# A change to a kernel

A Trainium2 kernel in raw Bass. Each change is traced through the code before it is run; then its result is given, and at the end why.

## The inputs

From the reference program:

~~~python
kernel_name = 'mk_decoder_postln_d2_seqx_r8_8a3c34'
~~~

The reference program's inputs, by name, type and shape:

~~~text
x: float32 [16, 128, 128]
ctx_2048: float32 [16, 128, 256]
mask_BxS2_fk1: float32 [16, 128]
L0_attn_norm_w: float32 [4, 128]
L0_attn_norm_b: float32 [4, 128]
L0_attn_in_proj_w: float32 [4, 512, 128]
L0_attn_conv_w: float32 [4, 256, 4]
L0_attn_conv_b: float32 [4, 256]
L0_attn_x_proj_w: float32 [4, 40, 256]
L0_attn_dt_proj_w: float32 [4, 256, 8]
L0_attn_dt_proj_b: float32 [4, 256]
L0_attn_A_log: float32 [4, 256, 16]
L0_attn_D: float32 [4, 256]
L0_attn_out_proj_w: float32 [4, 128, 256]
L0_attn_normf_w: float32 [128]
L0_attn_normf_b: float32 [128]
L0_xattn_W_src: float32 [256, 256]
L0_xattn_b_src: float32 [256]
L0_xattn_W_tgt: float32 [128, 128]
L0_xattn_b_tgt: float32 [128]
L0_xattn_W_out: float32 [128, 256]
L0_xattn_b_out: float32 [128]
L0_ffn_wqkv: float32 [2, 128, 1536]
L0_ffn_q_scale: float32 [2, 64]
L0_ffn_k_scale: float32 [2, 64]
L0_ffn_wo: float32 [2, 512, 128]
L0_ffn_ln_g: float32 [2, 128]
L0_ffn_ln_b: float32 [2, 128]
L0_ffn_w1: float32 [2, 128, 682]
L0_ffn_b1: float32 [2, 682]
L0_ffn_w2: float32 [2, 341, 128]
L0_ffn_b2: float32 [2, 128]
L1_attn_w_attn: float32 [384, 128]
L1_attn_b_attn: float32 [384]
L1_attn_w_proj: float32 [128, 128]
L1_attn_b_proj: float32 [128]
L1_xattn_Wq: float32 [128, 1024]
L1_xattn_Wkv: float32 [256, 2048]
L1_xattn_null_kv: float32 [2, 64]
L1_xattn_Wout: float32 [1024, 128]
L1_xattn_ln_scale: float32 [128]
L1_xattn_ln_bias: float32 [128]
L1_ffn_ln_g: float32 [128]
L1_ffn_ln_b: float32 [128]
L1_ffn_w1: float32 [512, 128]
L1_ffn_w2: float32 [128, 512]
~~~

## The kernel

This version passes the check below. Parts that the changes do not touch are left out, as marked.

~~~python
from contextlib import ExitStack
import numpy as np
import concourse.bass as bass
from concourse import mybir
ALU = mybir.AluOpType
ACT = mybir.ActivationFunctionType
F32 = mybir.dt.float32
BF16 = mybir.dt.bfloat16
U16 = mybir.dt.uint16
U32 = mybir.dt.uint32
AX = mybir.AxisListType
P = 128
NB = 16
T = 128
C = 128
BANK = 512
QB = 4
QT = QB * T
# ... lines 19 to 21 left out
MD = 256
MC = MD // P
DS = 16
DR = 8
XPM = 2 * DS + DR
M_IN = 0
M_XP = M_IN + 2 * MD
M_DT = M_XP + MC * XPM
M_CB = M_DT + MD
M_DB = M_CB + MC
M_NW = M_DB + MC
M_NB = M_NW + 1
# ... lines 34 to 39 left out
def quadratic():
    quad = 1.0 / 3 - 3.0 / 8 * TINY
    root = quad ** 0.5
    shift = (-0.5 + 9.0 / 64 * TINY ** 2) / (2 * root)
    return root, shift, 1.0 - TINY ** 3 / 128 - shift ** 2
# ... lines 45 to 48 left out
    def sb(self, name, shape, dt=F32):
        return self.ctx.enter_context(self.nc.sbuf_tensor(f"{self.tag}_{name}", shape, dt))
# ... lines 51 to 67 left out
def ln_stats(dve, chain, tiles, stats, mv, mv_ready):
    for j, t in enumerate(tiles):
        last = dve.bn_stats(stats[:, j, :], t)
    chain.link(last)
    for j in range(len(tiles)):
        last = dve.bn_aggr(mv[:, j, :], stats[:, j, :])
    last.then_inc(mv_ready, 1)
# ... lines 75 to 79 left out
def ln_apply(dve, srcs, outs, mv, rstd):
    for j, (s, o) in enumerate(zip(srcs, outs)):
        last = dve.tensor_scalar(o, s, mv[:, j, 0:1], rstd[:, j:j + 1], ALU.subtract, ALU.mult)
    return last
class Weights:
    def __init__(self, nc, ctx, tag, w_dram, rows_dram=None):
        self.tag, self.w_dram, self.rows_dram = tag, w_dram, rows_dram
        self.W = ctx.enter_context(nc.sbuf_tensor(tag + "_W", [P, w_dram.shape[1]], F32))
# ... lines 88 to 96 left out
def load_constants(nc, k, x, cst):
    with ExitStack() as ctx:
# ... lines 99 to 101 left out
        with nc.Block() as block:
            @block.sync
            def _(sp):
                sp.dma_start(k["X"][:, :, :], x).then_inc(loaded, 16)
                sp.dma_start(k["ident"][:, :], cst["mats"][:, 0:P]).then_inc(loaded, 16)
# ... lines 107 to 109 left out
            def _(dve):
                dve.memset(k["neghalf"][:, :], -0.5).then_inc(cast, 1)
                dve.memset(k["vertex"][:, :], quadratic()[1]).then_inc(cast, 1)
                dve.memset(k["tiny"][:, :], TINY).then_inc(cast, 1)
                dve.wait_ge(loaded, 64)
                dve.tensor_copy(k["identb"][:, :], k["ident"][:, :]).then_inc(cast, 1)
# ... lines 116 to 118 left out
def mamba_phase(nc, k, w_dram, taps_dram, next_weights):
    R, ident, neghalf = k["R"], k["ident"], k["neghalf"]
    NQ = NB // QB
    NK = MC * DS
    LAG = 3
    PROJECT_AT = LAG + 8
    OUT_AT = LAG + 10
    SLOTS = 4
    STEPS = 2 * MC
    NC = DS // 2
    H_SLOTS = 6
    rows_dram = nc.dram_tensor("m_rows_dram", [2, 2 * DS, QT], F32)
    with ExitStack() as ctx:
# ... lines 132 to 135 left out
        hT = s.sb("hT", [P, QB, T + 3])
        taps = s.sb("taps", [P, MC, 4, P])
        convw = s.sb("convw", [P, MC, 4, P])
        v = s.sb("v", [XPM, QT])
        ab = s.sb("ab", [P, MC, QT])
        rl = s.sb("rl", [P, MC, QT])
        se = s.sb("se", [P, MC, QT])
        small = s.sb("small", [P, MC, QT])
        center = s.sb("center", [P, QB])
        zs = s.sb("zs", [P, 3, MC, QT])
        u = s.sb("u", [P, 3, MC, QT])
        dt = s.sb("dt", [P, 2, MC, QT])
        dtu1 = s.sb("dtu1", [P, 2, QT])
        dBu1 = s.sb("dBu1", [P, 4, QT])
# ... lines 150 to 155 stand in the diff
        stats = s.sb("stats", [P, QB, 6])
        mv = s.sb("mv", [P, QB, 2])
        rstd = s.sb("rstd", [P, QB])
        ps = s.banks()
# ... lines 160 to 170 stand in the diff
        cols = lambda lay, a, n: Wp[:, lay, a:a + n]
        inw = [cols(lay, M_IN, 2 * MD) for lay in range(2)]
        xpw = [cols(lay, M_XP, MC * XPM).rearrange("p (k c) -> p k c", k=MC) for lay in range(2)]
        dtw = [cols(lay, M_DT, MD) for lay in range(2)]
        al = [cols(lay, M_AL, MC * DS).rearrange("p (k c) -> p k c", k=MC) for lay in range(2)]
        outw = Ws[:, M_OUT - M_WP:M_OUT - M_WP + MC * C].rearrange("p (k c) -> p k c", k=MC)
        tokens = lambda t: t.rearrange("p (b t) -> p b t", b=QB)
# ... lines 178 to 191 stand in the diff
            eng.wait_ge(q["a_done"], n)
            return ring_bank(n)
        held = [None]
        layer_slot = lambda j: (j + 1) // NQ % 2
        def ahead_tensor(pe, ar, w, i, j, to, three):
            if w == "turn":
                pe.wait_ge(q["xn_ready"], j + 1)
                bank = ar.fill(pe)
                for b in range(QB):
# ... lines 201 to 207 stand in the diff
                if tap == 0:
                    held[0] = ar.fill(pe)
# ... lines 210 to 249 stand in the diff
                act.activation(se[:, i, :], ab[:, i, :], ACT.Exp, scale=-1.0).then_inc(q["se_ready"], 1)
# ... lines 251 to 258 stand in the diff
                if j >= 1:
                    act.wait_ge(q["dA0_ready"], DS * j)
                    act.wait_ge(q["dA1_ready"], DS * j)
                act.activation(dt[:, to, i, :], se[:, i, :], ACT.Ln, bias=1.0).then_inc(q["log_ready"], 1)
            elif w == "apply":
                act.wait_ge(q["center_ready"], j + 1)
                for b in range(QB):
                    ins = act.activation(xn[:, b, :], R[:, quad * QB + b, :], ACT.Identity, bias=center[:, b:b + 1], scale=rstd[:, b:b + 1])
                ins.then_inc(q["xn_ready"], 1)
        def ahead_pool(pool, w, i, j, to, three):
            if w == "convw":
                pool.wait_ge(q["w_loaded"], 32 * max((j + 1) // NQ, 1))
                by_tap = inw[layer_slot(j)][:, 0:MD].rearrange("p (c e) -> p c e", c=MC).unsqueeze(2)
                pool.tensor_tensor(convw[:, :, :, :], taps[:, :, :, :], bc(by_tap, [P, MC, 4, P]), ALU.mult).then_inc(q["convw_ready"], 1)
            elif w == "rstd":
# ... lines 274 to 280 stand in the diff
            if w == "stats":
                ln_stats(dve, ch, tiles, stats, mv, q["mv_ready"])
            elif w == "center":
                dve.wait_ge(q["rstd_ready"], j + 1)
                dve.wait_ge(q["mv_ready"], j + 1)
                for b in range(QB):
                    ins = dve.tensor_scalar(center[:, b:b + 1], mv[:, b, 0:1], rstd[:, b:b + 1], -1.0, ALU.mult, ALU.mult)
# ... lines 288 to 306 stand in the diff
        in_order = [w for turn in sorted(AHEAD) for w in AHEAD[turn]]
        def decay(act, layer):
            if layer:
                act.wait_ge(q["w_loaded"], 32 * layer)
            count = max(layer, 1)
            act.activation(A[:, layer % 2, :, :], al[layer % 2], ACT.Exp).then_inc(q["exp_neg"], 1)
            act.wait_ge(q["exp_neg"], count)
            act.mul(A[:, layer % 2, :, :], A[:, layer % 2, :, :], -1.0).then_inc(q["A_ready"], 1)
        def load_ahead(sp, layer):
            sp.dma_start(Wp[:, layer % 2, :], w_dram[bass.ds(layer, 1), :, 0:M_WP].rearrange("l p w -> (l p) w")).then_inc(q["w_loaded"], 16)
            sp.dma_start(taps[:, :, :, :], taps_dram[bass.ds(layer, 1), :, :, :].rearrange("l c k e -> (l c) k e").partition_broadcast(P)).then_inc(q["w_loaded"], 16)
        def load_rows(sp, chunk, half):
            pair = 2 * (chunk % (DS // 2))
            src = rows_dram[half, :, :].rearrange("(k n) t -> k n t", k=2)[:, pair:pair + 2, :].rearrange("k n t -> k (n t)")
            sp.dma_start(rows[:, chunk % SLOTS, :, :], src.partition_broadcast(P)).then_inc(rows_in[chunk % SLOTS], 16)
        def rows_there(eng, g):
            chunk = g // STEPS
            if chunk >= 2:
# ... lines 325 to 334 stand in the diff
            END = QUADS * NK
            schedule = {}
            for j in range(ahead):
                for turn in sorted(AHEAD):
# ... lines 339 to 347 stand in the diff
                    def load_late(layer):
                        sp.dma_start(Ws[:, :], w_dram[bass.ds(layer, 1), :, M_WP:M_W].rearrange("l p w -> (l p) w")).then_inc(q["ws_loaded"], 16)
                    load_late(0)
                    for chunk in range(2, QUADS * NC):
                        f, m = divmod(chunk, NC)
# ... lines 353 to 359 stand in the diff
                            sp.wait_ge(q["a_used"], projected(f - 1))
                            load_late(layer)
                        if quad == 1 and m == 0 and layer == ML - 1:
                            next_weights.start(sp)
                        if chunk >= SLOTS:
# ... lines 365 to 371 stand in the diff
                    sp.wait_ge(q["ws_loaded"], 16 * ML)
                @block.vector
                def _(dve):
                    ch = Chain(dve, q["dve_step"])
                    def input_term(g):
                        f, i = divmod(g, NK)
                        if i % STEPS == 0:
                            rows_there(dve, g)
                        if i == 0 and f >= 1:
                            dve.wait_ge(q["dtu0_ready"], f)
                        if g >= MC:
                            dve.wait_ge(q["scan_done"], g - MC + 1)
# ... lines 384 to 390 stand in the diff
                    def output(f, c):
                        if f % NQ == 0 and c == 0:
                            dve.wait_ge(q["ws_loaded"], 16 * (f // NQ + 1))
                        dve.wait_ge(q["acc_done"], NK * (f + 1) - MC + c + 1)
                        dve.scalar_tensor_tensor(ps[:, c, :], u[:, f % 3, c, :], Ws[:, M_D - M_WP + c:M_D - M_WP + c + 1], ps[:, c, :], ALU.mult, ALU.add).then_inc(q["skipped"], 1)
                    def gate(f, c):
                        dve.wait_ge(q["skipped"], MC * f + c + 1)
                        dve.tensor_tensor(y[:, c, :], ps[:, c, :], zs[:, f % 3, c, :], ALU.mult).then_inc(q["y_ready"], 1)
                    input_term(0)
                    for g in range(END + OUT_AT + 1):
                        f, i = g // NK - 1, g % NK
                        if f >= 0 and i == LAG + 1:
                            output(f, 0)
                            output(f, 1)
                            gate(f, 0)
                            gate(f, 1)
                        if f >= 0 and i == OUT_AT:
                            dve.wait_ge(q["a_used"], projected(f) - 1)
                            dve.wait_ge(q["a_done"], projected(f))
                            tiles = R[:, f % NQ * QB:(f % NQ + 1) * QB, :]
                            out = ring_bank(projected(f)).rearrange("p (b c) -> p b c", b=QB)
                            dve.tensor_tensor(tiles, out, tiles, ALU.add).then_inc(q["a_used"], 1)
                        if g + 1 < END and (g + 1) % MC == 0:
                            input_term(g + 1)
                        if g < END:
                            scan(g)
                        for w, i, j in prepared(g):
                            if w == "stats" and j >= NQ - 1:
                                dve.wait_ge(q["a_used"], projected(j + 1 - NQ))
                            ahead_vector(dve, ch, w, i, j, (j + 1) % 2, (j + 1) % 3, (j + 1) % NQ)
                @block.gpsimd
                def _(pool):
                    def input_term(g):
# ... lines 424 to 429 stand in the diff
                            pool.wait_ge(q["scan_done"], g - 4 * MC + 1)
                        pool.tensor_tensor(term_of(g), dtu1[:, f % 2, :], row_of(g, 0), ALU.mult).then_inc(q["dbu1_done"], 1)
                    for g in range(1, 1 + 2 * MC, MC):
                        input_term(g)
                    for g in range(END):
                        pool.wait_ge(q["scan_done"], g + 1)
                        if g % STEPS == 0:
                            rows_there(pool, g)
                        if g >= 6:
                            pool.wait_ge(q["acc_done"], g - 5)
                        pool.tensor_tensor(hc[:, g % 6, :], h[:, g % H_SLOTS, :], row_of(g, 1), ALU.mult).then_inc(q["hc_done"], 1)
                        if g % MC == 0 and g + 5 < END:
                            input_term(g + 5)
                        for w, i, j in prepared(g):
# ... lines 444 to 446 left out
                def _(act):
                    def decays(g):
                        f, i = divmod(g, NK)
                        if f and i == 0 and f % NQ == 0:
                            act.wait_ge(q["A_ready"], f // NQ)
                        if i < MC and f >= 1:
                            act.wait_ge(q["dt_ready"], MC * (f - 1) + i + 1)
# ... lines 454 to 467 stand in the diff
                            ahead_scalar(act, w, i, j, (j + 1) % 2, (j + 1) % 3, (j + 1) % NQ)
                @block.tensor
                def _(pe):
                    ar = Ring(ps, RING_BANKS, q["a_done"], q["a_used"])
                    def summed(g):
                        f, i = divmod(g, NK)
                        pe.wait_ge(q["hc_done"], g + 1)
                        if f >= 1 and i < MC:
                            pe.wait_ge(q["y_ready"], MC * (f - 1) + i + 1)
                        pe.matmul(ps[:, g % MC, :], ident[:, :], hc[:, g % 6, :], start=(i < MC), stop=(i >= NK - MC)).then_inc(q["acc_done"], 1)
                    def project(f):
                        if f % NQ == 0:
                            pe.wait_ge(q["ws_loaded"], 16 * (f // NQ + 1))
                        pe.wait_ge(q["y_ready"], MC * (f + 1))
                        bank = ar.fill(pe)
                        for b in range(QB):
# ... lines 484 to 492 stand in the diff
                            if w == "in" and j % NQ == NQ - 1 and i == 0:
                                pe.wait_ge(q["w_loaded"], 32 * ((j + 1) // NQ))
                            if w == "conv" and j % NQ == NQ - 1 and i == 0:
                                pe.wait_ge(q["convw_ready"], (j + 1) // NQ)
                            ahead_tensor(pe, ar, w, i, j, (j + 1) % 2, (j + 1) % 3)
            s.barrier()
        with nc.Block(no_gpsimd_drain=True) as block:
            @block.sync
# ... lines 501 to 507 stand in the diff
                    load_rows(sp, chunk, 0)
                for slot in range(2):
                    sp.wait_ge(rows_in[slot], 16)
            @block.vector
# ... lines 512 to 522 stand in the diff
            def _(pool):
                for w, i in in_order:
                    ahead_pool(pool, w, i, 0, 0, 0)
            @block.scalar
            def _(act):
                act.wait_ge(q["w_loaded"], 32)
                decay(act, 0)
                for w, i in in_order:
                    ahead_scalar(act, w, i, 0, 0, 0, 0)
            @block.tensor
            def _(pe):
                ar = Ring(ps, RING_BANKS, q["a_done"], q["a_used"])
                pe.wait_ge(q["w_loaded"], 32)
                for w, i in in_order:
                    if w == "conv" and i == 0:
                        pe.wait_ge(q["convw_ready"], 1)
                    ahead_tensor(pe, ar, w, i, 0, 0, 0)
        s.barrier()
        all_layers()
class Ring:
    def __init__(self, ps, banks, done, used):
        self.ps, self.banks, self.done, self.used, self.n = ps, banks, done, used, 0
    def fill(self, pe):
        if self.n >= len(self.banks):
            pe.wait_ge(self.used, self.n - len(self.banks) + 1)
        self.n += 1
        return self.ps[:, self.banks[(self.n - 1) % len(self.banks)], :]
# ... lines 550 to 557 left out
ATT_SEMS = "scores_done scores_used probs_ready pt_done pt_used pv_done o_used".split()
def att_tensor(pe, q, ps, a, H, dh, G, mask, score_banks=(0, 1, 6), others=None, before_scores=None, before_values=None):
    NS = len(score_banks)
    def scores(h):
        bank = ps[:, score_banks[h % NS], :]
# ... lines 563 to 572 left out
    def transposed(h):
# ... lines 574 to 576 left out
        for b in range(QB):
            ins = pe.transpose(ps[:, PT_BANKS[h % 2], b * T:(b + 1) * T], a["prob"][:, h % NPR, b, 0:T], a["ident"][:, :])
        ins.then_inc(q["pt_done"], 1)
    def weighted(h):
        g, slot = h % G, (h // G) % 2
# ... lines 582 to 586 left out
        bank = ps[:, O_BANKS[slot], 0:QB * G * (dh + 1)].rearrange("p (b g d) -> p b g d", b=QB, g=G)
# ... lines 588 to 602 left out
def att_scalar(act, q, ps, a, H, scale, width, others=None):
    def to_sbuf(h):
# ... lines 605 to 607 left out
        act.copy(a["pT"][:, h % 2, :], ps[:, PT_BANKS[h % 2], :]).then_inc(q["pt_used"], 1)
    for h in range(H):
        act.wait_ge(q["scores_used"], h + 1)
        pr = a["prob"][:, h % NPR, :, 0:width]
        act.activation(pr, pr, ACT.Exp, scale=scale).then_inc(q["probs_ready"], 1)
# ... lines 613 to 617 left out
def att_vector(dve, chain, q, ps, a, H, dh, G, null=None, score_banks=(0, 1, 6), others=None):
    NS = len(score_banks)
    def finish(i):
# ... lines 621 to 624 left out
        if null is not None:
            dve.wait_ge(q["null_out"], i + 1)
            chain.link(dve.tensor_tensor(a["otmp"][:, :, :, :], o, null["part"][:, i % 2, :, :].unsqueeze(2), ALU.add))
# ... lines 628 to 630 left out
        dve.tensor_tensor(out, o[:, :, :, 0:dh], bc(a["rec"][:, :, 0:G].unsqueeze(3), [P, QB, G, dh]), ALU.mult).then_inc(q["o_used"], 1)
    done = 0
    for h in range(H):
# ... lines 634 to 648 left out
        dve.tensor_tensor(a["prob"][:, h % NPR, :, 0:T], s, bc(mx.unsqueeze(2), [P, QB, T]), ALU.subtract).then_inc(q["scores_used"], 1)
# ... lines 650 to 661 left out
def attention_phase(nc, k, d, kind):
    X, ident, neghalf = k["X"], k["ident"], k["neghalf"]
    H, dh, G = dict(cross0=(8, 16, 4), causal=(16, 8, 8), cross1=(16, 64, 1))[kind]
    scale = float(dh) ** -0.5
    HD = H * dh
    NC = HD // P
# ... lines 668 to 673 left out
    with ExitStack() as ctx:
# ... lines 675 to 701 left out
        ps = s.banks()
# ... lines 703 to 711 left out
        if kind == "cross1":
            a_ring = lambda: Ring(ps, (6, 7), q["a_done"], q["a_used"])
            hs = BANK // dh
            def schedule(now, before):
# ... lines 716 to 730 left out
                order = [w for h in range(-1, H + 1) for w in work[h] if w[0] != "y"]
# ... lines 732 to 735 left out
        def load_context(sp, quad):
            sp.dma_start(ctq[:, :, :], d["ctx"][:, :, bass.ds(quad * QT, QT)]).then_inc(q["ctx_loaded"], 16)
            if kind == "cross0":
                sp.dma_start(mrow[:, :], d["mask_r"][bass.ds(quad * QT, QT)].partition_broadcast(P)).then_inc(q["ctx_loaded"], 16)
        with nc.Block(no_gpsimd_drain=True) as block:
# ... lines 741 to 754 left out
            def _(dve):
                dve.memset(a["vo"][:, :, :, dh:dh + 1], 1.0).then_inc(q["init"], 1)
                if kind == "cross1":
                    dve.memset(nv[:, dh:dh + 1], 1.0).then_inc(q["init"], 1)
                    dve.memset(kz4[64:128, :, 0, :], 0.0).then_inc(q["init"], 1)
# ... lines 760 to 762 left out
                    dve.tensor_tensor(by_head(qn[:, :]), by_head(wq), bc(nk[:, :].unsqueeze(1), [P, H, dh]), ALU.mult).then_inc(q["dve_step"], 1)
                    dve.wait_ge(q["dve_step"], 1)
                    dve.tensor_reduce(wqn[:, :], by_head(qn[:, :]), AX.X, ALU.add).then_inc(q["init"], 1)
            @block.gpsimd
            def _(pool):
                if kind == "cross1":
                    pool.memset(kz4[0:64, :, 1, :], 0.0).then_inc(q["init"], 1)
        s.barrier()
        def run(quad, now, before, more=False):
            norms = (2 if kind == "cross1" else 1) if before else 0
            if kind == "cross1":
                order, work, at = schedule(now, before)
                null["at"] = lambda h: at[("n", 0)]
            with nc.Block(no_gpsimd_drain=True) as block:
                ahead = [] if before else d["ahead"]
                if KC == 2 and more or ahead:
                    @block.sync
                    def _(sp):
# ... lines 781 to 789 left out
                        else:
                            sp.wait_ge(q["a_used"], max(n for w, n in at.items() if w[0] in "kv"))
# ... lines 792 to 799 left out
                if kind == "cross1":
                    @block.tensor
                    def _(pe):
                        ar = a_ring()
                        def do(w):
# ... lines 805 to 809 left out
                            if w[0] == "y":
                                if ar.n:
                                    pe.wait_ge(q["a_used"], ar.n)
# ... lines 813 to 834 left out
                            ins.then_inc(q["a_done"], 1)
# ... lines 836 to 851 left out
                    def _(act):
                        ar = a_ring()
# ... lines 854 to 877 left out
                else:
                    @block.tensor
                    def _(pe):
                        ar, dr = a_ring(), d_ring()
                        if before:
                            project_out(pe, dr.fill(pe)).then_inc(q["d_done"], 1)
# ... lines 884 to 889 left out
                        ins.then_inc(q["a_done"], 1)
# ... lines 891 to 899 left out
                        pe.matmul(kring.fill(pe), wq, xT[:, :], start=True, stop=True).then_inc(kring.done, 1)
# ... lines 901 to 905 left out
                        ar.drained(pe)
# ... lines 907 to 918 left out
                        ins.then_inc(q["a_done"], 1)
                    if now:
                        @block.scalar
                        def _(act):
                            ar = a_ring()
                            act.copy(xT[:, :], ar.take(act)).then_inc(q["a_used"], 1)
                            if kind == "causal":
                                act.activation(kT[:, :], ar.take(act), ACT.Identity, bias=bk).then_inc(q["a_used"], 1)
                                act.activation(a["qT"][:, 0, :], ar.take(act), ACT.Identity, bias=bq).then_inc(q["a_used"], 1)
                            att_scalar(act, q, ps, a, H, scale, width)
                            act.copy(a["oT"][:, 0, :], ar.take(act)).then_inc(q["a_used"], 1)
                @block.gpsimd
                def _(pool):
                    def norm(j):
                        ln_rstd(pool, QB, mv, rstd, neghalf, 1e-6 if j + 1 < norms else 1e-5, q["mv_ready"], j + 1, q["pool_step"], j + 1, q["rstd_ready"])
                    if kind == "cross1" and now:
                        for h in range(H):
# ... lines 936 to 938 left out
                            pool.tensor_tensor(null["part"][:, h % 2, :, :], bc(a["prob"][:, h % NPR, :, T:T + 1], [P, QB, dh + 1]),
                                               bc(nv[:, :].unsqueeze(1), [P, QB, dh + 1]), ALU.mult).then_inc(q["null_out"], 1)
# ... lines 941 to 946 left out
                def _(dve):
# ... lines 948 to 950 left out
                    last = quad * QB - QB if now else quad * QB
# ... lines 952 to 997 left out
                    if kind != "cross1":
                        def split(h):
                            dve.tensor_scalar(a["kz"][:, h, :], kT[:, :], head(h), None, ALU.mult).then_inc(q["kz_ready"], 1)
# ... lines 1001 to 1031 left out
def join_phase(nc, k, tag, normf_dram=None):
    X, R, neghalf = k["X"], k["R"], k["neghalf"]
    NQ = NB // QB
    own = normf_dram is not None
    first = NQ if own else 0
    with ExitStack() as ctx:
# ... lines 1038 to 1046 left out
        order = ([("S", 0), ("S", 1), ("A", 0), ("S", 2), ("A", 1), ("S", 3), ("A", 2), ("J", 0), ("A", 3)] if own else [("J", 0)])
# ... lines 1048 to 1091 left out
FL, FH, FD, FHID, FHC = 2, 8, 64, 341, 3
# ... lines 1093 to 1098 left out
def local_phase(nc, k, w_dram, rows_dram, rot_dram):
    X, R, ident, neghalf, shift = k["X"], k["R"], k["ident"], k["neghalf"], k["shift"]
    H, dh, HD = FH, FD, FH * FD
    NC = HD // P
    with ExitStack() as ctx:
        s = Scope(nc, ctx, "f")
        W = s.sb("W", [P, F_W])
# ... lines 1106 to 1115 left out
        hT = s.sb("hT", [P, QT])
# ... lines 1117 to 1128 left out
        ps = s.banks()
# ... lines 1130 to 1145 left out
                dve.tensor_copy(R[:, :, :], X[:, :, :]).then_inc(q["init"], 1)
# ... lines 1147 to 1163 left out
        def vector_order(steps):
            order, held = [], []
# ... lines 1166 to 1174 left out
        def run(quad, now, before):
# ... lines 1176 to 1178 left out
            last = quad * QB - QB if now else quad * QB
            kz4 = a["kz"][:, :, :].rearrange("p (c e) t -> p c e t", e=2)
            with nc.Block(no_gpsimd_drain=True) as block:
                @block.tensor
                def _(pe):
                    ar, dr = a_ring(), d_ring()
                    def turn(tile_of):
# ... lines 1186 to 1242 left out
                def _(act):
                    ar = a_ring()
# ... lines 1245 to 1361 left out
                        dve.tensor_tensor(tab[:, 2 * w, :], rot[:, 2 * w, :], sc, ALU.mult).then_inc(q["init"], 1)
                        dve.tensor_tensor(tab[:, 2 * w + 1, 0:half], rot[:, 2 * w + 1, 0:half], sc[:, half:dh], ALU.mult).then_inc(q["init"], 1)
                        dve.tensor_tensor(tab[:, 2 * w + 1, half:dh], rot[:, 2 * w + 1, half:dh], sc[:, 0:half], ALU.mult).then_inc(q["init"], 1)
# ... lines 1365 to 1370 left out
QH = 512
# ... lines 1372 to 1378 left out
def abs_quantile(nc, k, s, tag, a, n, buf, small, ones, ps):
# ... lines 1380 to 1387 left out
    W = 256
# ... lines 1389 to 1495 left out
def quantised_mlp_phase(nc, k, weights, out):
    X, ident, neghalf = k["X"], k["ident"], k["neghalf"]
    N1, N2 = NB * T, QHC * NB * T
    with ExitStack() as ctx:
        s = Scope(nc, ctx, "q")
        W = weights.W
# ... lines 1502 to 1506 left out
        NQ = NB // QB
        xq = s.sb("xq", [P, NQ, QB, C])
        hT = s.sb("hT", [P, NQ, QT])
        hq = s.sb("hq", [P, N1], BF16)
        G = s.sb("G", [P, QHC, N1])
        buf = dict(hi=s.sb("hi", [P, N2], U16), lo=s.sb("lo", [P, N2], U16), junk=s.sb("junk", [P, N2], U16),
                   t=s.sb("t", [P, 2, N1]), m=s.sb("m", [P, 2, N1]))
        small = {x: s.sb(x, [P, 1]) for x in "cand pre total count signs step rank amax inv s unit most".split()}
        small.update(base=s.sb("base", [P, QHC]), lower=s.sb("lower", [P, QHC]), word=s.sb("word", [P, 2], U16),
                     mask=s.sb("mask", [P, 1], mybir.dt.uint32))
# ... lines 1517 to 1525 left out
        ps = s.banks()
# ... lines 1527 to 1553 left out
        with nc.Block(no_gpsimd_drain=True) as block:
# ... lines 1555 to 1579 left out
            def _(act):
                for n in range(NQ):
                    act.wait_ge(q["turned_done"], n + 1)
                    act.activation(hT[:, n, :], ps[:, n, :], ACT.Identity,
                                   bias=W[:, 2 * QH + 1:2 * QH + 2], scale=W[:, 2 * QH:2 * QH + 1]).then_inc(q["hT_ready"], 1)
# ... lines 1585 to 1660 left out
def program(nc, ins, out):
    with ExitStack() as ctx:
        sb = lambda n, shape, dt=F32: ctx.enter_context(nc.sbuf_tensor(n, shape, dt))
        k = dict(
            X=sb("X", [P, NB, C]), R=sb("R", [P, NB, C]), ident=sb("ident", [P, P]), shift=sb("shift", [P, P]),
# ... lines 1666 to 1684 left out
def layouts(i):
# ... lines 1686 to 1702 left out
    xp = i["L0_attn_x_proj_w"].transpose(0, 2, 1)
# ... lines 1704 to 1750 left out
    decay = ((hd + f(0.4 * FD)) / f(1.4 * FD))[None, :] ** power[:, None]
# ... lines 1752 to 1761 left out
    ins = {n: nc.dram_tensor(f"in_{n}", a.shape, mybir.dt.from_np(a.dtype), kind="ExternalInput").ap() for n, a in arrays.items()}
# ... lines 1763 to 1766 left out
~~~

## The check

Each version is built for the chip and then run in the instruction-level simulator with its race detector on. The run must end, and the outputs must be finite and agree with the reference within bounds. A version can fail by a data race, a semaphore race, a deadlock, NaN or inf, wrong values, a read of memory that it has not written, or a refusal by the build. The simulator fills memory that was never written with NaN and refuses most reads of bytes that still belong to an earlier tile.

## Change 1, to the kernel above

~~~diff
--- before.py
+++ after.py
@@ -150,6 +150,10 @@
         rows = s.sb("rows", [P, SLOTS, 2, 2 * QT])
         A = s.sb("A", [P, 2, MC, DS])
         dA0 = s.sb("dA0", [P, 3, QT])
+        dA1 = s.sb("dA1", [P, 2, QT])
+        BT = s.sb("BT", [P, 2, QB, XPM])
+        dtuT = s.sb("dtuT", [P, QB, P])
+        gT = s.sb("gT", [P, 2, QB, P])
         h = s.sb("h", [P, H_SLOTS, QT])
         hc = s.sb("hc", [P, 6, QT])
         y = s.sb("y", [P, MC, QT])
@@ -160,11 +164,18 @@
         names = ("w_loaded ws_loaded init dve_step exp_neg A_ready pool_step mv_ready rstd_ready xn_ready a_done a_used "
                  "convw_ready staged rows_in0 rows_in1 rows_in2 rows_in3 square_ready abs_ready relu_ready small_ready center_ready se_ready log_ready "
                  "dt_ready dtu0_ready dtu1_ready dbu0_done dbu1_done dA0_ready dA1_ready scan_done hc_done "
-                 "acc_done skipped y_ready ").split()
+                 "acc_done skipped y_ready back_ready back_done ").split()
         q = {n: s.sem(n) for n in names}
         DTU0_BANK, D0_BANK, DECAY1_BANKS = 2, 3, (6, 7)
-        decay_of = lambda g: dA0[:, g // MC % 3, :] if g % MC == 0 else ps[:, DECAY1_BANKS[g // MC % 2], :]
-        term_of = lambda g: ps[:, D0_BANK, :] if g % MC == 0 else dBu1[:, g // MC % 4, :]
+        bank1_of = lambda g: ps[:, DECAY1_BANKS[g // MC % 2], :]
+        def decay_of(g):
+            if g % MC == 0:
+                return dA0[:, g // MC % 3, :]
+            return dA1[:, backs(g) % 2, :] if back_of(g) else bank1_of(g)
+        def term_of(g):
+            if g % MC == 0:
+                return ps[:, D0_BANK, :]
+            return bank1_of(g) if back_of(g) else dBu1[:, g // MC % 4, :]
         row_of = lambda g, which: rows[:, g // STEPS % SLOTS, which, (g // MC % 2) * QT:(g // MC % 2 + 1) * QT]
         rows_in = [q[f"rows_in{slot}"] for slot in range(SLOTS)]
         RING_BANKS = (4, 5)
@@ -178,14 +189,19 @@
         AHEAD = {-14: [("stats", 0), ("rstd", 0)], -9: [("center", 0)], -8: [("apply", 0)], -6: [("turn", 0)],
                  -4: [("convw", 0), ("hT", 0)], -2: [("in", 0)], -1: [("in", 1)], 0: [("zc", 0)], 1: [("zc", 1), ("conv", 0)],
                  2: [("conv", 1)], 3: [("conv", 2), ("conv", 3)], 4: [("conv", 4), ("conv", 5)], 5: [("conv", 6)], 6: [("conv", 7)],
-                 8: [("gate", 0)], 11: [("decay", 0)], 12: [("xp", 0)], 15: [("proj", 0)], 16: [("dtp", 0), ("dtp", 1)], 18: [("soft", 0)],
+                 8: [("gate", 0)], 11: [("decay", 0)], 12: [("xp", 0)], 15: [("proj", 0)], 16: [("bt", 0), ("dtp", 0)], 17: [("btc", 0)], 18: [("dtp", 1), ("soft", 0)],
                  19: [("square", 0)], 20: [("soft", 1)], 21: [("square", 1)], 22: [("log", 0), ("series", 0)], 23: [("log", 1)],
-                 24: [("series", 1), ("pick", 0)], 25: [("add", 0), ("pick", 1)], 26: [("add", 1)], 27: [("dtu", 1)], 30: [("dtu", 0)]}
+                 24: [("series", 1), ("pick", 0)], 25: [("add", 0), ("pick", 1)], 26: [("add", 1)], 27: [("dtu", 1)], 28: [("dtt", 0)], 29: [("dttc", 0)], 30: [("dtu", 0)]}
         GATE = 8
-        OUT_AFTER = 1 + 2 * MC
-        RING = 8
-        def taken(j, n):
-            return RING * j + n + (j if n > OUT_AFTER else max(j - 1, 0))
+        BACK = {3: 3, 6: 5, 8: 12, 11: 14, 14: 25}
+        back_of = lambda g: g % MC == 1 and g % NK // MC in BACK
+        backs = lambda g: sum(1 for e in range(g + 1) if back_of(e))
+        order = {}
+        def numbered(items):
+            for item in items:
+                order[item] = len(order) + 1
+        fills = lambda w, i: w in ("turn", "in", "xp", "bt", "dtp", "dtt") or (w == "conv" and i % 4 == 0)
+        taken = lambda w, i, j: order[w, i, j]
         def ring_bank(n):
             return ps[:, RING_BANKS[(n - 1) % 2], :]
         def given(eng, n):
@@ -201,7 +217,7 @@
                     ins = pe.transpose(bank[:, b * T:(b + 1) * T], xn[:, b, :], ident[:, :])
                 ins.then_inc(q["a_done"], 1)
             elif w == "in":
-                pe.wait_ge(q["a_used"], taken(j, 1))
+                pe.wait_ge(q["a_used"], taken("turn", 0, j))
                 pe.matmul(ar.fill(pe), inw[layer_slot(j)][:, MD + i * P:MD + (i + 1) * P], hT[:, :, 3:], start=True, stop=True).then_inc(q["a_done"], 1)
             elif w == "conv":
                 c, tap = divmod(i, 4)
@@ -210,40 +226,52 @@
                 ins = pe.matmul(held[0], convw[:, c, tap, :], hT[:, :, tap:tap + T], start=(tap == 0), stop=(tap == 3))
                 if tap == 3:
                     ins.then_inc(q["a_done"], 1)
+            elif w == "bt":
+                pe.wait_ge(q["a_used"], taken("xp", 0, j))
+                bank = ar.fill(pe)
+                for b in range(QB):
+                    ins = pe.transpose(bank[:, b * XPM:(b + 1) * XPM], v[:, b * T:(b + 1) * T], ident[0:XPM, 0:XPM])
+                ins.then_inc(q["a_done"], 1)
+            elif w == "dtt":
+                pe.wait_ge(q["dtu1_ready"], j + 1)
+                bank = ar.fill(pe)
+                for b in range(QB):
+                    ins = pe.transpose(bank[:, b * P:(b + 1) * P], dtu1[:, to, b * T:(b + 1) * T], ident[:, :])
+                ins.then_inc(q["a_done"], 1)
             elif w == "xp":
-                pe.wait_ge(q["a_used"], taken(j, 1 + 2 * MC))
+                pe.wait_ge(q["a_used"], taken("conv", 4, j))
                 bank = ar.fill(pe)
                 for c in range(MC):
                     ins = pe.matmul(bank[0:XPM], xpw[layer_slot(j)][:, c, :], u[:, three, c, :], start=(c == 0), stop=(c == MC - 1))
                 ins.then_inc(q["a_done"], 1)
             elif w == "dtp":
-                pe.wait_ge(q["a_used"], taken(j, 6))
+                pe.wait_ge(q["a_used"], taken("xp", 0, j))
                 pe.matmul(ar.fill(pe), dtw[layer_slot(j)][0:XPM, i * P:(i + 1) * P], v[:, :], start=True, stop=True).then_inc(q["a_done"], 1)
         def ahead_scalar(act, w, i, j, to, three, quad):
             if w == "hT":
                 if j >= 1:
                     act.wait_ge(q["dt_ready"], MC * j)
-                act.activation(hT[:, :, 3:], tokens(given(act, taken(j, 1))), ACT.Identity, bias=cols(layer_slot(j), M_NB, 1), scale=cols(layer_slot(j), M_NW, 1)).then_inc(q["a_used"], 1)
+                act.activation(hT[:, :, 3:], tokens(given(act, taken("turn", 0, j))), ACT.Identity, bias=cols(layer_slot(j), M_NB, 1), scale=cols(layer_slot(j), M_NW, 1)).then_inc(q["a_used"], 1)
             elif w == "zc":
                 if j >= 2 and i == 0:
                     act.wait_ge(q["y_ready"], MC * (j - 1))
-                act.copy(zs[:, three, i, :], given(act, taken(j, 2 + i))).then_inc(q["a_used"], 1)
+                act.copy(zs[:, three, i, :], given(act, taken("in", i, j))).then_inc(q["a_used"], 1)
             elif w == "gate":
-                act.wait_ge(q["a_used"], taken(j, 1 + MC))
+                act.wait_ge(q["a_used"], taken("in", 1, j))
                 for c in range(MC):
                     act.activation(zs[:, three, c, :], zs[:, three, c, :], ACT.Silu)
                 for c in range(MC):
-                    act.activation(u[:, three, c, :], given(act, taken(j, 2 + MC + c)), ACT.Silu, bias=cols(layer_slot(j), M_CB + c, 1)).then_inc(q["a_used"], 1)
+                    act.activation(u[:, three, c, :], given(act, taken("conv", 4 * c, j)), ACT.Silu, bias=cols(layer_slot(j), M_CB + c, 1)).then_inc(q["a_used"], 1)
                 act.preload_act_table_set("natural_log_exp_and_others")
             elif w == "proj":
                 if j >= 1:
                     act.wait_ge(q["staged"], 16 * j)
-                act.wait_ge(q["a_used"], taken(j, 6) - 1)
-                act.copy(v[:, :], given(act, taken(j, 6))[0:XPM]).then_inc(q["a_used"], 1)
+                act.wait_ge(q["a_used"], taken("xp", 0, j) - 1)
+                act.copy(v[:, :], given(act, taken("xp", 0, j))[0:XPM]).then_inc(q["a_used"], 1)
             elif w == "soft":
                 if j >= 1:
                     act.wait_ge(q["dt_ready"], MC * j)
-                bank, bias = given(act, taken(j, 7 + i)), cols(layer_slot(j), M_DB + i, 1)
+                bank, bias = given(act, taken("dtp", i, j)), cols(layer_slot(j), M_DB + i, 1)
                 act.activation(ab[:, i, :], bank, ACT.Abs, bias=bias).then_inc(q["abs_ready"], 1)
                 act.activation(rl[:, i, :], bank, ACT.Relu, bias=bias).then_inc(q["relu_ready"], 1)
                 act.wait_ge(q["abs_ready"], MC * j + i + 1)
@@ -251,8 +279,12 @@
             elif w == "square":
                 act.wait_ge(q["se_ready"], MC * j + i + 1)
                 act.wait_ge(q["relu_ready"], MC * j + i + 1)
-                act.activation(ring_bank(taken(j, 7 + i)), se[:, i, :], ACT.Square, scale=quadratic()[0], bias=k["vertex"][:, :]).then_inc(q["square_ready"], 1)
+                act.activation(ring_bank(taken("dtp", i, j)), se[:, i, :], ACT.Square, scale=quadratic()[0], bias=k["vertex"][:, :]).then_inc(q["square_ready"], 1)
                 act.activation(small[:, i, :], se[:, i, :], ACT.Relu, scale=-1.0, bias=k["tiny"][:, :]).then_inc(q["small_ready"], 1)
+            elif w == "btc":
+                act.copy(BT[:, to, :, :], given(act, taken("bt", 0, j))[:, 0:QB * XPM].rearrange("p (b n) -> p b n", b=QB)).then_inc(q["a_used"], 1)
+            elif w == "dttc":
+                act.copy(dtuT[:, :, :], given(act, taken("dtt", 0, j)).rearrange("p (b c) -> p b c", b=QB)).then_inc(q["a_used"], 1)
             elif w == "decay" and j % NQ == NQ - 1:
                 decay(act, (j + 1) // NQ)
             elif w == "log":
@@ -274,7 +306,7 @@
                 ln_rstd(pool, QB, mv, rstd, neghalf, 1e-5, q["mv_ready"], j + 1, q["pool_step"], j + 1, q["rstd_ready"])
             elif w == "dtu" and i == 1:
                 pool.wait_ge(q["dt_ready"], MC * j + MC)
-                pool.wait_ge(q["a_used"], taken(j, 1 + 2 * MC))
+                pool.wait_ge(q["a_used"], taken("conv", 4, j))
                 pool.tensor_tensor(dtu1[:, to, :], dt[:, to, 1, :], u[:, three, 1, :], ALU.mult).then_inc(q["dtu1_ready"], 1)
         def ahead_vector(dve, ch, w, i, j, to, three, quad, first=False):
             tiles = [R[:, quad * QB + b, :] for b in range(QB)]
@@ -288,19 +320,19 @@
                 ins.then_inc(q["center_ready"], 1)
             elif w == "series":
                 dve.wait_ge(q["square_ready"], MC * j + i + 1)
-                bank = ring_bank(taken(j, 7 + i))
+                bank = ring_bank(taken("dtp", i, j))
                 ch.link(dve.scalar_tensor_tensor(bank, bank, quadratic()[2], se[:, i, :], ALU.add, ALU.mult))
             elif w == "pick":
                 dve.wait_ge(q["log_ready"], MC * j + i + 1)
                 dve.wait_ge(q["small_ready"], MC * j + i + 1)
-                dve.copy_predicated(dt[:, to, i, :], small[:, i, :].bitcast(U32), ring_bank(taken(j, 7 + i))).then_inc(q["a_used"], 1)
+                dve.copy_predicated(dt[:, to, i, :], small[:, i, :].bitcast(U32), ring_bank(taken("dtp", i, j))).then_inc(q["a_used"], 1)
             elif w == "add":
-                dve.wait_ge(q["a_used"], taken(j, 7 + i))
+                dve.wait_ge(q["a_used"], taken("dtp", i, j))
                 dve.wait_ge(q["relu_ready"], MC * j + i + 1)
                 dve.tensor_tensor(dt[:, to, i, :], dt[:, to, i, :], rl[:, i, :], ALU.add).then_inc(q["dt_ready"], 1)
             elif w == "dtu" and i == 0:
                 dve.wait_ge(q["dt_ready"], MC * j + 1)
-                dve.wait_ge(q["a_used"], taken(j, 1 + 2 * MC))
+                dve.wait_ge(q["a_used"], taken("conv", 4, j))
                 if not first:
                     dve.wait_ge(q["dbu0_done"], DS * (j + 1))
                 dve.tensor_tensor(ps[:, DTU0_BANK, :], dt[:, to, 0, :], u[:, three, 0, :], ALU.mult).then_inc(q["dtu0_ready"], 1)
@@ -325,10 +357,12 @@
                 eng.wait_ge(rows_in[chunk % SLOTS], 16 * (chunk // SLOTS + (chunk % SLOTS >= 2)))
         def rows_free(sp, chunk):
             sp.wait_ge(q["dbu0_done"], DS // NC * (chunk - SLOTS + 1))
-            sp.wait_ge(q["dbu1_done"], DS // NC * (chunk - SLOTS + 1))
+            last = STEPS * (chunk - SLOTS + 1)
+            sp.wait_ge(q["dbu1_done"], last // MC - backs(last - 1))
             sp.wait_ge(q["hc_done"], STEPS * (chunk - SLOTS + 1))
         def stage_rows(sp, half):
             sp.dma_start(rows_dram[half, :, :], v[0:2 * DS, :]).then_inc(q["staged"], 16)
+        numbered([(w, i, 0) for w, i in in_order if fills(w, i)])
         def all_layers():
             QUADS = ML * NQ
             ahead = QUADS - 1
@@ -339,9 +373,12 @@
                     at = turn if j or turn > GATE else (turn - min(AHEAD)) * (GATE + 2) // (GATE - min(AHEAD))
                     schedule.setdefault(NK * j + at, []).extend((w, i, j) for w, i in AHEAD[turn])
             prepared = lambda g: schedule.get(g, [])
-            def projected(f):
-                j = f + 1
-                return taken(j, OUT_AFTER) + 1 if j < ahead else RING * ahead + j
+            order.clear()
+            for g in range(END + PROJECT_AT + 1):
+                if g >= NK and g % NK == PROJECT_AT:
+                    numbered([("project", 0, g // NK - 1)])
+                numbered([item for item in prepared(g) if fills(*item[0:2])])
+            projected = lambda f: taken("project", 0, f)
             with nc.Block(no_gpsimd_drain=True) as block:
                 @block.sync
                 def _(sp):
@@ -353,7 +390,7 @@
                         layer, quad = divmod(f, NQ)
                         if quad == 1 and m == 1 and layer < ML - 1:
                             if layer:
-                                sp.wait_ge(q["a_used"], taken(layer * NQ - 2, RING))
+                                sp.wait_ge(q["a_used"], taken("dtp", 1, layer * NQ - 2))
                                 sp.wait_ge(q["convw_ready"], layer)
                             load_ahead(sp, layer + 1)
                         if quad == 0 and m == 7 and layer:
@@ -365,7 +402,7 @@
                             rows_free(sp, chunk)
                         load_rows(sp, chunk, f % 2)
                         if m == NC - 1 and f < ahead:
-                            sp.wait_ge(q["a_used"], taken(f, 6))
+                            sp.wait_ge(q["a_used"], taken("xp", 0, f))
                             stage_rows(sp, (f + 1) % 2)
                             sp.wait_ge(q["staged"], 16 * (f + 1))
                     next_weights.wait(sp)
@@ -384,7 +421,12 @@
                         dve.tensor_tensor(term_of(g), ps[:, DTU0_BANK, :], row_of(g, 0), ALU.mult).then_inc(q["dbu0_done"], 1)
                     def scan(g):
                         dve.wait_ge(q["dA0_ready" if g % MC == 0 else "dA1_ready"], g // MC + 1)
-                        dve.wait_ge(q["dbu0_done" if g % MC == 0 else "dbu1_done"], g // MC + 1)
+                        if back_of(g):
+                            dve.wait_ge(q["back_done"], backs(g))
+                        elif g % MC == 0:
+                            dve.wait_ge(q["dbu0_done"], g // MC + 1)
+                        else:
+                            dve.wait_ge(q["dbu1_done"], g // MC + 1 - backs(g))
                         if g >= H_SLOTS:
                             dve.wait_ge(q["hc_done"], g - H_SLOTS + 1)
                         dve.tensor_tensor_scan(h[:, g % H_SLOTS, :], decay_of(g), term_of(g), 0.0, ALU.mult, ALU.add).then_inc(q["scan_done"], 1)
@@ -424,6 +466,8 @@
                         f, i = divmod(g, NK)
                         if i % STEPS == 1:
                             rows_there(pool, g)
+                        if back_of(g):
+                            return
                         if i == 1 and f >= 1:
                             pool.wait_ge(q["dtu1_ready"], f)
                         if g // MC >= 4:
@@ -454,14 +498,27 @@
                         behind = 3 * MC if g % MC == 0 else 2 * MC
                         if g >= behind:
                             act.wait_ge(q["scan_done"], g - behind + 1)
+                        if g >= behind and g % MC and back_of(g - behind) and not back_of(g):
+                            act.mul(tokens(bank1_of(g))[:, :, 0:1], ident[:, 0:QB].unsqueeze(2), 0.0)
                         act.activation(tokens(decay_of(g))[:, :, 1:T], tokens(dt[:, f % 2, g % MC, :])[:, :, 1:T],
                                        ACT.Exp, scale=A[:, f // NQ % 2, g % MC, i // MC:i // MC + 1]).then_inc(q["dA0_ready" if g % MC == 0 else "dA1_ready"], 1)
+                    def scaled(g):
+                        f, n = g // NK, g % NK // MC
+                        slot = backs(g) % 2
+                        if backs(g) > 2:
+                            act.wait_ge(q["back_done"], backs(g) - 2)
+                        for b in range(QB):
+                            ins = act.activation(gT[:, slot, b, :], dtuT[:, b, :], ACT.Copy, scale=BT[:, f % 2, b, n:n + 1])
+                        ins.then_inc(q["back_ready"], 1)
                     for g in range(3):
                         decays(g)
                     for g in range(END):
                         ready = g + 4 if g % MC == 0 else g + 2
                         if ready < END:
                             decays(ready)
+                        for n, turn in BACK.items():
+                            if g % NK == turn:
+                                scaled(g - turn + MC * n + 1)
                         for w, i, j in prepared(g):
                             if w == "hT" and j % NQ == NQ - 1:
                                 act.wait_ge(q["w_loaded"], 32 * ((j + 1) // NQ))
@@ -484,9 +541,17 @@
                             for c in range(MC):
                                 ins = pe.matmul(bank[:, b * C:(b + 1) * C], y[:, c, b * T:(b + 1) * T], outw[:, c, :], start=(c == 0), stop=(c == MC - 1))
                         ins.then_inc(q["a_done"], 1)
+                    def turned_back(g):
+                        pe.wait_ge(q["back_ready"], backs(g))
+                        pe.wait_ge(q["scan_done"], g - 2 * MC + 1)
+                        for b in range(QB):
+                            ins = pe.transpose(bank1_of(g)[:, b * T:(b + 1) * T], gT[:, backs(g) % 2, b, :], ident[:, :])
+                        ins.then_inc(q["back_done"], 1)
                     for g in range(END + PROJECT_AT + 1):
                         if g >= NK and g % NK == PROJECT_AT:
                             project(g // NK - 1)
+                        if g + 1 < END and back_of(g + 1):
+                            turned_back(g + 1)
                         if LAG <= g < END + LAG:
                             summed(g - LAG)
                         for w, i, j in prepared(g):
@@ -501,7 +566,7 @@
             def _(sp):
                 load_ahead(sp, 0)
                 sp.wait_ge(q["w_loaded"], 32)
-                sp.wait_ge(q["a_used"], taken(0, 6))
+                sp.wait_ge(q["a_used"], taken("xp", 0, 0))
                 stage_rows(sp, 0)
                 sp.wait_ge(q["staged"], 16)
                 for chunk in range(2):
@@ -512,11 +577,12 @@
             def _(dve):
                 dve.memset(hT[:, :, 0:3], 0.0).then_inc(q["init"], 1)
                 dve.memset(dA0[:, :, :].rearrange("p s (b t) -> p s b t", b=QB)[:, :, :, 0:1], 0.0).then_inc(q["init"], 1)
+                dve.memset(dA1[:, :, :].rearrange("p s (b t) -> p s b t", b=QB)[:, :, :, 0:1], 0.0).then_inc(q["init"], 1)
                 for bank in DECAY1_BANKS:
                     dve.memset(tokens(ps[:, bank, :])[:, :, 0:1], 0.0).then_inc(q["init"], 1)
                 dve.wait_ge(q["w_loaded"], 32)
                 ch = Chain(dve, q["dve_step"])
-                dve.wait_ge(q["init"], 4)
+                dve.wait_ge(q["init"], 5)
                 for w, i in in_order:
                     ahead_vector(dve, ch, w, i, 0, 0, 0, 0, first=True)
             @block.gpsimd
~~~

### Trace

1. Hunks in order.
 - Buffers: new SBUF dA1, BT, dtuT, gT.
 - Semaphores: back_ready and back_done.
 - `decay_of` and `term_of`: for "back" odd g, the decay is in dA1 and the term in PSUM bank 6 or 7.
 - AHEAD: gains bt, btc, dtt and dttc, and moves ("dtp", 1) to turn 18.
 - `taken`: becomes a lookup in `order`.
 - PE: bt and dtt fill ring banks 4 and 5. ACT: btc and dttc drain them.
 - Pool, DVE and SP waits are renamed.
 - `rows_free` and `scan` subtract `backs`, and the pool `input_term` returns early for a back g.
 - ACT: an added `act.mul` and `scaled`. PE: added `turned_back`.
 - Prologue: memset of dA1, and the init wait goes from 4 to 5.

2. Constants. QB=4, QT=512, MC=2, NK=32, STEPS=4. BACK keys 3, 6, 8, 11, 14 give i = 7, 13, 17, 23, 29. Their turns 3, 5, 12, 14, 25 rise in the same order, so `backs` counts match issue order.

3. Space. dA1 is 4096 bytes per partition, BT 1280, dtuT 2048, gT 4096: 11520 in all. The printed tiles of this phase come to roughly 150 KB, X and R add 16 KB, and the prefetched weights have left-out widths. The total cannot be formed; nothing printed shows it over the limit.

4. Does the numbering equal the real fill order? In the prologue `in_order` gives turn 1, in 2 and 3, conv 4 and 5, xp 6, bt 7, dtp 8 and 9, dtt 10; PE walks the same list. In the main loop PE emits project, then `prepared(g)`, and `numbered` does the same. The last project, at g = END+11, is inside `range(END + PROJECT_AT + 1)`. `Ring.fill` uses bank (n-1)%2, as `ring_bank` does. Numbering agrees.

5. Can the ring jam? Fill n waits for a_used >= n-2. Prologue: dtp1 (9) needs 7, which btc gives; ACT runs btc (turn 17) before soft 0 (18). dtt (10) needs 8, from pick 0. Mid-run the order is dtp1 = M, turn M+1 (g=26), dtt M+2 (28), in0 M+3 (30), in1 M+4. dtt needs M (pick 1, turn 25) and dtu1_ready from the pool at turn 27. Pool at 27 needs scan 27 and acc_done 22, the latter from PE loop 24. Scan 27 needs the decay that ACT issued at loop 25. No cycle appears.

6. Can a_used be met by increments out of order? hT's increment M+1 waits for `dt_ready` MC*j, hence add 1, which waits for a_used at dtp1. dttc comes after dtu1_ready, which needs both adds and so pick 1; after hT it is the same queue. btc follows proj on ACT, and the picks wait for log and series results that ACT produces after btc. Every count has one meaning. proj still waits for `taken("xp", 0, j) - 1`, which is project for j>=1 and conv 4 for j=0.

7. bt operands. v[:, b*T:(b+1)*T] is [40,128], ident[0:40,0:40] matches, and the outputs cover columns 0 to 159, exactly those btc reads. PE waits for a_used of xp, so v is written. The next proj overwrites v only after a_done of a later fill, behind bt on PE, whose matmuls complete in order per the Trainium skill's TensorE page. BT is picked by `to`=(j+1)%2 and read as f%2 with f=j+1; the prologue writes slot 0 for frame 0.

8. Is the term right? Rows 0:16 of v are the k=0 half that `row_of(g, 0)` reads, so BT[t, b, n] is B at state n. gT[t, c] = dtuT[t, c]*B[t], with scale one value per partition (t). Its transpose gives [c, t], four 128-column blocks filling the 512-column bank. dtuT comes from dtu1, channel half 1, as odd g needs. The values agree. Scale as a [P,1] pointer is an operand form the ScalarE page gives.

9. dtuT is single. Its last read for frame f is `scaled` at turn 25; dttc overwrites at 29, behind a_done of dtt, which PE issues after `turned_back` has waited for that `back_ready`. Is dttc's write visible to `scaled` at turn 3 of the next frame without a direct wait? In middle frames zc 1 (turn 1) waits for a_done of in1 = M+4, whose fill waited for a_used M+2, which is dttc. The last frame has no zc. There `decays` at turn 3, before `scaled`, handles i=5 and waits for scan_done through i=1. That scan waits for dA1_ready from the decay that ACT issued at the previous loop 31, after dttc at 29, on a strict FIFO. The path holds there too.

10. gT has two slots: `act.wait_ge(q["back_done"], backs(g) - 2)`. Turn 14 (backs 4) waits for 2, the transpose at PE loop 12; turn 5 of the next frame (backs 7) waits for 5, PE loop 28. Neither depends on that ACT step. `back_ready` comes from the last of four FIFO writes.

11. Banks 6 and 7. `turned_back(g)` waits for scan_done g-3, so scan g-4, the previous reader of that bank, is done; that scan was behind the decay write there. For a back g, ACT writes dA1 instead. The next ACT writer is `decays(g+4)`, which waits for scan_done g+1, so PE's write and DVE's read are over. No collision is left.

12. Column 0. Transposes overwrite the zeros at the token starts. For n = 5, 10, 13 and the next frame's 0, `act.mul` writes [P,4,1] zeros from the finite ident; n=8 follows 6 but is itself back, so it needs none. The mul precedes the signalling activation on the FIFO, so dA1_ready covers it. dA1's own column 0 is memset. Init increments are hT, dA0, dA1 and two banks: five, matching the wait.

13. Counts. Scan of i=7 waits for back_done 1; i=9 waits for dbu1_done 4 (i=1, 3, 5, 9). That is g//MC+1 - backs = 5-1 = 4. `rows_free` for a chunk ending at last=8: 4-1 = 3, namely i=1, 3, 5. The pool calls `rows_there` before its early return, which matters at i=17. dA1's slot: two backs earlier is long scanned.

14. Renamed waits: `taken("dtp", 1, ...)` replaces the former eighth fill and conv 4 the former fifth, each the same event. Does `order.clear()` disturb the prologue? `all_layers()` is called after the prologue block is written. That s.barrier resets the semaphores is in left-out lines, but the old counts for j=0 also restarted.

15. Weighing. No fault was found. The riskiest new access is the transpose into a bank shared with decays, closed by `pe.wait_ge(q["scan_done"], g - 2 * MC + 1)` and the zeroing mul. The unseen space total is the remaining doubt. The forecast is a pass.

Verdict before the run: it passes the check (chance of passing: 82 in 100).

### Result

The version passed the check. It also gave the right result on a Trainium2 chip.

## Why change 1 passed

A near version failed with a data race:

~~~text
RaceCondition: Single-core race (core 0)
READ(m_rows) without proper synchronization with prior op WRITE(m_rows) that updates m_rows_in3 to 16, but this READ only waited on m_rows_in3 >= 0. The prior op is SDMA packets on HWDGE queue of SP (qSPDynamicHW) engines 0,1,2,3,4,5,6,7,8,9,10,11,12,13,14,15 (#11 on engine 0).
Prior Instruction I-293 :  SP DMACopy out=[dt.float32@m_rows_set+6144:[[8192, 128], [1024, 2], [1, 1024]]] in=[dt.float32@m_rows_dram_set+3072:[[0, 128], [8192, 2], [1, 1024]]] queue=qSPDynamicHW mode=Copy oob_is_err=True cce_op=AluOpType.bypass single_packet=False ant_dge_precooked=True  update:S[m_rows_in3]+=16
[cut]
~~~

From that version to this one:

~~~diff
--- before.py
+++ after.py
@@ -465,8 +465,8 @@
                     def input_term(g):
                         f, i = divmod(g, NK)
+                        if i % STEPS == 1:
+                            rows_there(pool, g)
                         if back_of(g):
                             return
-                        if i % STEPS == 1:
-                            rows_there(pool, g)
                         if i == 1 and f >= 1:
                             pool.wait_ge(q["dtu1_ready"], f)
@@ -499,5 +499,5 @@
                         if g >= behind:
                             act.wait_ge(q["scan_done"], g - behind + 1)
-                        if g >= behind and back_of(g - behind) and g % MC:
+                        if g >= behind and g % MC and back_of(g - behind) and not back_of(g):
                             act.mul(tokens(bank1_of(g))[:, :, 0:1], ident[:, 0:QB].unsqueeze(2), 0.0)
                         act.activation(tokens(decay_of(g))[:, :, 1:T], tokens(dt[:, f % 2, g % MC, :])[:, :, 1:T],
~~~

The easiest place to break is the wait for loaded rows on the Pool queue. Frame positions 13, 17 and 29 are both back terms and positions with `i % STEPS == 1`, so they return early and are also the calls that wait for a new chunk. Here `rows_there(pool, g)` stands before `if back_of(g): return`, so the wait survives although the multiply is skipped.

The near version returned first. Call 13 then skipped the wait for chunk 3, and `input_term(15)`, issued at Pool loop 10, read `row_of(15, 0)` from slot 3. The Pool's other wait for that chunk, under `if g % STEPS == 0`, comes at loop 12. By loop 10 the Pool has waited only for scan 10, while DVE waits for chunk 3 at its loop 11, so nothing orders the load indirectly.

The message fits: its write starts at `m_rows_set+6144`, which is 3 slots of 2048 elements, and it adds to `m_rows_in3`. The read waited only for 0, where `rows_there` would ask for 16. The reader's instruction is cut off, so `input_term(15)` is likely.

The deciding rule is the Trainium skill's: DMA data has landed only at the full count of 16. The missing wait comes from the code.

The trace in hindsight. The forecast was right. Step 13 decided it: "The pool calls rows_there before its early return". It names i=17; 13 and 29 depend on the order too, and 13 comes first.

Step 11 has two false generalities. "that scan was behind the decay write there" fails for i=17: the bank's previous content is the transpose for 13, whose decay is in dA1. "The next ACT writer is `decays(g+4)`" fails for i=13: `decays(17)` writes dA1, and the next decay in that bank is `decays(21)`.

Step 6 credits ACT with the series result, which DVE computes from ACT's square; the order that it argues still holds.

Step 14 rested on a left-out barrier and step 3 on left-out widths; the build's acceptance settles the space doubt. The passing check and the right result on the chip support the ring numbering for this program.

To carry over. When an early return skips some iterations of a producer, check whether a skipped iteration also carried the semaphore wait that later iterations rely on, and compare the skipped indices with the indices at which that wait is made.
